# A change to a kernel

A Trainium2 kernel in raw Bass. Each change is traced through the code before it is run; then its result is given, and at the end why.

## The inputs

The reference program's inputs, by name, type and shape:

~~~text
L0_attn_x: float32 [8, 1024, 128]
L0_attn_Qw: float32 [128, 128]
L0_attn_Kw: float32 [128, 128]
L0_attn_Vw: float32 [128, 128]
L0_ffn_Wg: float32 [16, 128]
L0_ffn_bias_corr: float32 [16]
L0_ffn_W1: float32 [16, 64, 128]
L0_ffn_W2: float32 [16, 128, 64]
L0_ffn_Ws1: float32 [128, 128]
L0_ffn_Ws2: float32 [128, 128]
~~~

## The kernel

This version passes the check below. Parts that the changes do not touch are left out, as marked.

~~~python
from contextlib import ExitStack
import concourse.bass as bass
from concourse import mybir
F32 = mybir.dt.float32
F32R = mybir.dt.float32r
BF16 = mybir.dt.bfloat16
I32 = mybir.dt.int32
ALU = mybir.AluOpType
ACT = mybir.ActivationFunctionType
AX = mybir.AxisListType
P = 128
LN_EPS = 1e-5
TOPK_G = 2
TOPK = 4
N_GRP = 4
ROUTE_SCALE = 2.5
ROUTE_EPS = 1e-20
ABSENT = -3.0e38
PICKED = 3.4028234663852886e38
RSQRT_GUESS = 0x5f3759df
MASKED = -1.0e30
class FfnSems:
    def __init__(self, sem, tag):
# ... lines 24 to 27 left out
        self.xn_done = sem(tag + "xn_done")
        self.xn2_done = sem(tag + "xn2_done")
# ... lines 30 to 35 left out
        self.route = sem(tag + "route")
        self.wsum_done = sem(tag + "wsum_done")
        self.norm_done = sem(tag + "norm_done")
        self.scw_done = sem(tag + "scw_done")
        self.scwT_done = sem(tag + "scwT_done")
        self.wT_done = sem(tag + "wT_done")
# ... lines 42 to 73 left out
def macaron_kernel(nc, x, Qw, Kw, Vw, Wg, bias_corr, W1, W2, Ws1, Ws2, out):
    B, S, D = x.shape
    E, I, _ = W1.shape
    NT = B * S // P
    TG = 4
    GT = TG * P
    NG = NT // TG
    F = E * I + Ws1.shape[0]
    NCH = F // P
    NC = E * I // P
    QT = S // P
    EG = E // N_GRP
    UN = 2
    AHEAD = 4
    HB = 3
    RING = 6
    PREP = 4
    PR = 4
    PADT = QT
    assert D == P and Ws1.shape[0] == P and NCH * UN % RING == 0 and NCH * UN % HB == 0 and NG % UN == 0 and PADT >= 2 * TG
    x_v = x.rearrange("b (t p) d -> p (b t) d", p=P)
    out_v = out.rearrange("b (t p) d -> p (b t) d", p=P)
    scratch = nc.dram_tensor("scratch", [2, NG, E, GT], F32, kind="Internal").ap()
    with ExitStack() as ctx:
        def sb(name, shape, dt=F32):
            return ctx.enter_context(nc.sbuf_tensor(name, shape, dt))
        def sem(name):
            return ctx.enter_context(nc.semaphore(name))
        x_sb = sb("x_sb", [P, NT + PADT, D])
        w_raw = sb("w_raw", [P, 2 * NCH * P])
        w1_raw = w_raw[:, 0:NCH * P].rearrange("p (c n) -> p c n", n=P)
# ... lines 105 to 175 left out
        HQ = QT // 2
# ... lines 177 to 179 left out
        psum = ctx.enter_context(nc.psum_tensor("psum", [P, 8, 512], F32))
# ... lines 181 to 190 left out
        x_rest = sem("x_rest")
# ... lines 192 to 196 left out
        FF = [FfnSems(sem, "f0_"), FfnSems(sem, "f1_")]
        AT = AttentionSems(sem)
        def wait(eng, s, value):
            if not (isinstance(value, int) and value <= 0):
                eng.wait_ge(s, value)
        block = ctx.enter_context(nc.Block())
        @block.sync
        def _(sp):
# ... lines 205 to 207 left out
            sp.dma_start(w1_raw[:, 0:NC, :], w1_rows).then_inc(w1_in, 16)
            sp.dma_start(w1_raw[:, NC, :], Ws1).then_inc(w1_in, 16)
            for g in range(2, 4):
                sp.dma_start(x_sb[:, TG * g:TG * (g + 1), :], x_v[:, TG * g:TG * (g + 1), :]).then_inc(x_in[g], 16)
            sp.dma_start(x_sb[:, 4 * TG:NT, :], x_v[:, 4 * TG:NT, :]).then_inc(x_rest, 16)
            def ffn(phase):
                F = FF[phase]
                def spread(n, u):
                    sp.wait_ge(F.wT_done, n + 1)
                    row = scratch[phase, bass.ds(n, 1)].rearrange("n e t -> (n e) t")
                    sp.dma_start(row, wT[:]).then_inc(F.w_stored, 16)
                    sp.wait_ge(F.w_stored, 16 * (n + 1))
                    if not (isinstance(n, int) and n < 2):
                        sp.wait_ge(F.s_done, NCH * (n - 1) + 1)
                    for e in range(P // I):
                        src = scratch[phase, bass.ds(n, 1)].rearrange("n (c e) t -> (n e) c t", e=P // I)[e:e + 1]
                        sp.dma_start(wb[e * I:(e + 1) * I, u], src.broadcast_to([I, NC, GT])).then_inc(F.w_loaded, 16)
                def store(g):
                    sp.wait_ge(F.res_done, g + 1)
                    sp.dma_start(out_v[:, bass.ds(g * TG, TG), :], x_sb[:, bass.ds(g * TG, TG), :]).then_inc(stored, 16)
                for n in range(2 * UN):
                    spread(n, n % UN)
                    if phase == 1 and n == 2 * UN - 1:
                        store(n - 3)
                with sp.Fori(2, NG // UN) as i:
                    for u in range(UN):
                        spread(i * UN + u, u)
                        if phase == 1:
                            store(i * UN + u - 3)
                if phase == 1:
                    for g in range(NG - 3, NG):
                        store(g)
            ffn(0)
            ffn(1)
            sp.wait_ge(stored, 16 * NG)
        @block.gpsimd
        def _(pool):
# ... lines 245 to 253 left out
            nc.gpsimd.affine_select(out=earlier[:], in_=earlier[:], compare_op=ALU.is_gt, fill=0.0, base=0,
                                    pattern=[[0, TG], [1, N_GRP], [-1, N_GRP]], channel_multiplier=0).then_inc(const_done, 1)
            nc.gpsimd.memset(x_sb[:, NT:NT + PADT, :], 0.0).then_inc(const_done, 1)
            def inv_std(S_, n, tiles, readers=()):
                pool.wait_ge(S_.var_done, n + 1)
                for r in readers:
                    wait(pool, r, n)
                nc.gpsimd.tensor_tensor(rstd[:, 0:tiles], mv[:, 0:tiles, 1], neg_half[:, 0:tiles],
                                        ALU.pow).then_inc(S_.rstd_done, 1)
            def ffn(F):
                def norm_root(g):
                    pool.wait_ge(F.wsum_done, g + 1)
                    wait(pool, F.scw_done, g)
                    nc.gpsimd.tensor_tensor(wroot[:], wsum[:], neg_half[:, 0:TG], ALU.pow).then_inc(F.norm_done, 1)
                def lo_part(m, j):
                    pool.wait_ge(F.sq_done, m + 1)
                    nc.gpsimd.tensor_tensor(g_lo[:, j % RING, :], g_f[:, j % RING, :], g_hi[:, j % RING, :].bitcast(F32),
                                            ALU.subtract).then_inc(F.glo_done, 1)
                def body(i, last):
                    for u in range(UN):
                        g = i * UN + u
                        for c in range(NCH):
                            j = u * NCH + c
                            if c == 2 and not last:
                                inv_std(F, g + PREP, TG, (F.xn_done, F.xn2_done))
                            if not (last and j + AHEAD >= UN * NCH):
                                lo_part(i * (UN * NCH) + j + AHEAD, (j + AHEAD) % (UN * NCH))
                            if c == 2 and not last:
                                norm_root(g + 2)
                for n in range(3):
                    inv_std(F, n, TG, (F.xn_done, F.xn2_done))
                norm_root(0)
                inv_std(F, 3, TG, (F.xn_done, F.xn2_done))
                norm_root(1)
                for m in range(AHEAD):
                    lo_part(m, m)
                body(0, False)
                with pool.Fori(1, NG // UN - 1) as i:
                    body(i, False)
                body(NG // UN - 1, True)
            ffn(FF[0])
            with pool.Fori(0, B + 1) as n:
                inv_std(AT, n, QT)
            ffn(FF[1])
        @block.scalar
        def _(sc):
# ... lines 300 to 307 left out
            sc.dma_start(vw[:], Vw).then_inc(small_in, 16)
            def normalise(F, g, t):
                if t == 0:
                    sc.wait_ge(F.shift_done, g + 1)
                    wait(sc, F.xnT_done, g)
                ins = nc.scalar.activation(xn[:, t, :], x_sb[:, bass.ds(g * TG + t, 1), :].rearrange("p t d -> p (t d)"),
                                           ACT.Identity, bias=shift[:, t:t + 1], scale=rstd[:, t:t + 1])
                if t == TG // 2 - 1:
                    ins.then_inc(F.xn_done, 1)
            sc.wait_ge(const_done, 5)
            copy(identb[:], ident[:]).then_inc(m_copied, 1)
            for t in range(TG // 2):
                normalise(FF[0], 0, t)
            for w in range(5):
                sc.wait_ge(wt_done, w + 1)
# ... lines 323 to 325 left out
                elif w < 4:
                    copy(w2_hi[:, 4 * (w - 2):4 * (w - 2) + 4, :].rearrange("p c n -> p (c n)"), src).then_inc(wt_hi, 1)
                else:
                    copy(w1_hi[:, NC, :], src[:, 0:P])
                    copy(w2_hi[:, NC, :], src[:, P:2 * P])
# ... lines 331 to 337 left out
            def ffn(F, phase):
                def x_copy(g, u):
                    sc.wait_ge(F.xnT_done, g + 1)
                    wait(sc, F.xlo_done, g - 1)
                    wait(sc, F.lg_done, g - 1)
                    copy(x_f[:, u, :], tr_ps).then_inc(F.xf_done, 1)
                def x_hi_copy(g, u):
                    sc.wait_ge(F.xf_done, g + 1)
                    wait(sc, F.up_done, NCH * (g - 1))
                    copy(x_hi[:, u, :], x_f[:, u, :]).then_inc(F.xhi_done, 1)
                def sigmoid(g, u):
                    sc.wait_ge(F.lg_done, g + 1)
                    wait(sc, F.scw_done, g - 1)
                    nc.scalar.activation(scores[:, u].rearrange("p t e -> p (t e)"), lg_ps[:, 0:TG * E],
                                         ACT.Sigmoid).then_inc(F.sig_done, 1)
                def wT_copy(g):
                    sc.wait_ge(F.scwT_done, g + 1)
                    wait(sc, F.w_stored, 16 * g)
                    copy(wT[:], wT_ps[0:E, :]).then_inc(F.wT_done, 1)
                def oT_copy(g, u):
                    sc.wait_ge(F.down_done, NCH * (g + 1))
                    wait(sc, F.oTr_done, g)
                    copy(oT[:], o_ps[u]).then_inc(F.oT_copied, 1)
                def square(m, j):
                    sc.wait_ge(F.s_done, m + 1)
                    wait(sc, F.down_done, m + 1 - RING)
                    nc.scalar.activation(g_hi[:, j % RING, :], s_sb[:, j % RING, :], ACT.Square)
                    nc.scalar.activation(g_f[:, j % RING, :], s_sb[:, j % RING, :], ACT.Square).then_inc(F.sq_done, 1)
                def body(i, first, last):
                    for u in range(UN):
                        g = i * UN + u
                        for c in range(NCH):
                            j = u * NCH + c
                            if not (last and j + AHEAD >= UN * NCH):
                                square(i * (UN * NCH) + j + AHEAD, (j + AHEAD) % (UN * NCH))
                            if c == 0 and not (first and u == 0):
                                oT_copy(g - 1, 1 - u)
                            if c == 1 and not last:
                                x_copy(g + 3, 1 - u)
                            if c == 3 and not last:
                                sigmoid(g + 3, 1 - u)
                            if c == 4 and not last:
                                x_hi_copy(g + 2, u)
                            if c == 5 and not last:
                                wT_copy(g + 2)
                            if 6 <= c < 6 + TG // 2 and not last:
                                normalise(F, g + PREP, c - 6)
                for n in range(PREP):
                    if phase == 1 or n > 0:
                        for t in range(TG // 2):
                            normalise(F, n, t)
                    if n < 3:
                        x_copy(n, n % UN)
                        sigmoid(n, n % UN)
                    if n < 2:
                        x_hi_copy(n, n)
                    if 1 <= n <= 2:
                        wT_copy(n - 1)
                for m in range(AHEAD):
                    square(m, m)
                body(0, True, False)
                with sc.Fori(1, NG // UN - 1) as i:
                    body(i, False, False)
                body(NG // UN - 1, False, True)
                oT_copy(NG - 1, (NG - 1) % UN)
            def attention():
                A = AT
                def z_hi_copy(b, u, half):
                    sc.wait_ge(A.t_done, 2 * b + half + 1)
                    copy(z_hi[:, u, half * 512:half * 512 + 512], misc_ps).then_inc(A.zhi_done, 1)
                def q_hi_copy(b, u, half):
                    sc.wait_ge(A.q_done, 2 * b + half + 1)
                    copy(q_hi[:, u, half * 512:half * 512 + 512], misc_ps).then_inc(A.qhi_done, 1)
                def uT_copy(b, half):
                    sc.wait_ge(A.u_done, 2 * b + half + 1)
                    wait(sc, A.out_done, 2 * (b - 1) + half + 1)
                    copy(uT[:, half, :], u_ps).then_inc(A.uT_done, 1)
                def exp(b, t, u):
                    m = QT * b + t
                    sc.wait_ge(A.max_done, m + 1)
                    wait(sc, A.tp_done, m + 1 - PR)
                    w = (t + 1) * P
                    nc.scalar.activation(prob[:, t % PR, 0:w], sc_ps[t % 2][:, 0:w], ACT.Exp, bias=nmax[:, u, t:t + 1],
                                         accum_out=rsum[:, u, t:t + 1]).then_inc(A.exp_done, 1)
                def pT_copy(b, t):
                    m = QT * b + t
                    half, q0 = t // HQ, (t % HQ) * P
                    sc.wait_ge(A.tp_done, m + 1)
                    if t % HQ == 0:
                        wait(sc, A.u_done, 2 * (b - 1) + half + 1)
                    copy(pT[half][:, 0:t + 1, q0:q0 + P],
                         tp_ps[:, 0:(t + 1) * P].rearrange("p (k q) -> p k q", q=P)).then_inc(A.pT_done, 1)
                def body(i, first):
                    for u in range(UN):
                        b = i * UN + u
                        old = not (first and u == 0)
                        for t in range(QT):
                            exp(b, t, u)
                            if t >= 2:
                                pT_copy(b, t - 2)
                            elif old:
                                pT_copy(b - 1, QT + t - 2)
                            if t == 0:
                                if old:
                                    uT_copy(b - 1, 0)
                                q_hi_copy(b, u, 1)
                            if t == 3 and old:
                                uT_copy(b - 1, 1)
                            if t == 5:
                                z_hi_copy(b + 1, 1 - u, 0)
                            if t == 6:
                                z_hi_copy(b + 1, 1 - u, 1)
                            if t == 7:
                                q_hi_copy(b + 1, 1 - u, 0)
                z_hi_copy(0, 0, 0)
                z_hi_copy(0, 0, 1)
                q_hi_copy(0, 0, 0)
                body(0, True)
                with sc.Fori(1, B // UN) as i:
                    body(i, False)
                pT_copy(B - 1, QT - 2)
                uT_copy(B - 1, 0)
                pT_copy(B - 1, QT - 1)
                uT_copy(B - 1, 1)
# ... lines 462 to 465 left out
        def _(v):
# ... lines 467 to 481 left out
                    cs = slice(4 * (w - 2), 4 * (w - 2) + 4)
                    flat = lambda a: a[:, cs, :].rearrange("p c n -> p (c n)")
                    tt(flat(w2_lo), src, f32(flat(w2_hi)), ALU.subtract).then_inc(wt_free, 1)
                elif w == 4:
                    tt(w1_lo[:, NC, :], src[:, 0:P], f32(w1_hi[:, NC, :]), ALU.subtract)
                    tt(w2_lo[:, NC, :], src[:, P:2 * P], f32(w2_hi[:, NC, :]), ALU.subtract).then_inc(wt_free, 1)
            def carry(place):
                nc.vector.memset(tick[:, place:place + 1], 0.0)
            def norm_stats(S_, n, tile0, tiles):
                for t in range(tiles):
                    nc.vector.bn_stats(bn[:, t, :], x_sb[:, bass.ds(tile0 + t, 1), :].rearrange("p t d -> p (t d)")).then_inc(S_.stat, 1)
            def norm_mean(S_, n, tiles, base):
                v.wait_ge(S_.stat, base + n * (2 * tiles) + tiles)
                carry(0)
                for t in range(tiles):
                    nc.vector.bn_aggr(mv[:, t, :], bn[:, t, :]).then_inc(S_.stat, 1)
            def norm_eps(S_, n, tiles, base):
                v.wait_ge(S_.stat, base + (n + 1) * (2 * tiles))
                nc.vector.tensor_scalar(mv[:, 0:tiles, 1], mv[:, 0:tiles, 1], LN_EPS, None, ALU.add).then_inc(S_.var_done, 1)
            def norm_apply(S_, n, tile0, tiles, dst, done):
                v.wait_ge(S_.rstd_done, n + 1)
                for t in range(tiles):
                    ins = nc.vector.tensor_scalar(dst[:, t, :], x_sb[:, bass.ds(tile0 + t, 1), :].rearrange("p t d -> p (t d)"),
                                                  mv[:, t, 0:1], rstd[:, t:t + 1], ALU.subtract, ALU.mult)
                ins.then_inc(done, 1)
            F0 = FF[0]
            def ffn(F, phase):
                base = n_const if phase == 0 else 0
                STEPS = (2, 7, 4, 6, 4, 4, 5, 5, 1, 0)
                N_ROUTE = sum(STEPS)
                def norm_shift(g):
                    v.wait_ge(F.rstd_done, g + 1)
                    wait(v, F.xn_done, g)
                    wait(v, F.xn2_done, g)
                    nc.vector.scalar_tensor_tensor(shift[:], mv[:, 0:TG, 0], -1.0, rstd[:, 0:TG],
                                                   ALU.mult, ALU.mult).then_inc(F.shift_done, 1)
                def norm(g):
                    norm_stats(F, g, g * TG, TG)
                    wait(v, F.shift_done, g)
                    norm_mean(F, g, TG, base)
                    norm_eps(F, g, TG, base)
                    norm_shift(g)
                    for t in range(TG // 2, TG):
                        normalise(g, t)
                def normalise(g, t):
                    v.wait_ge(F.shift_done, g + 1)
                    wait(v, F.xnT_done, g)
                    ins = nc.vector.tensor_scalar(xn[:, t, :], x_sb[:, bass.ds(g * TG + t, 1), :].rearrange("p t d -> p (t d)"),
                                                  rstd[:, t:t + 1], shift[:, t:t + 1], ALU.mult, ALU.add)
                    if t == TG - 1:
                        ins.then_inc(F.xn2_done, 1)
                def x_lo_part(g, u):
                    v.wait_ge(F.xhi_done, g + 1)
                    tt(x_lo[:, u, :], x_f[:, u, :], f32(x_hi[:, u, :]), ALU.subtract).then_inc(F.xlo_done, 1)
                def route(g, u, part):
                    at = [g * N_ROUTE, sum(STEPS[:part])]
                    score = scores[:, u]
                    def do(ins):
                        ins.then_inc(F.route, 1)
                        at[1] += 1
                    def settled():
                        v.wait_ge(F.route, at[0] + at[1])
                    newton = (lambda: do(nc.vector.scalar_tensor_tensor(inv_u[:], inv[:], -0.5, score, ALU.mult, ALU.mult)),
                              lambda: do(tt(inv_w[:], inv_u[:], inv[:], ALU.mult)),
                              lambda: do(nc.vector.scalar_tensor_tensor(inv[:], inv_w[:], 1.5, inv[:], ALU.add, ALU.mult)))
                    if part == 0:
                        v.wait_ge(F.sig_done, g + 1)
                        wait(v, F.scw_done, g)
                        do(tt(choice[:], score, bias_bc[:].unsqueeze(1).to_broadcast([P, TG, E]), ALU.add))
                        do(nc.vector.tensor_scalar(inv[:].bitcast(I32), score.bitcast(I32), -0.5, float(RSQRT_GUESS), ALU.mult, ALU.add))
                    if part == 1:
                        settled()
                        ch = choice[:].rearrange("p t (g e) -> p (t g) e", e=EG)
                        do(tt(pair_hi[:], ch[:, :, 0:2], ch[:, :, 2:4], ALU.max))
                        do(tt(pair_lo[:], ch[:, :, 0:2], ch[:, :, 2:4], ALU.min))
                        newton[0]()
                        settled()
# ... lines 559 to 561 left out
                        newton[1]()
                    if part == 2:
                        settled()
                        do(tt(top2a[:], top2a[:], top2b[:], ALU.max))
# ... lines 566 to 568 left out
                        newton[0]()
                    if part == 3:
                        settled()
                        gj = gscore[:].unsqueeze(2).to_broadcast([P, TG, N_GRP, N_GRP])
# ... lines 573 to 580 left out
                        do(tt(beats[:], beats[:], beats_eq[:], ALU.add))
                    if part == 4:
                        settled()
                        do(nc.vector.tensor_reduce(grank[:].rearrange("p t g -> p (t g)"),
# ... lines 585 to 591 left out
                        newton[1]()
                    if part == 5:
                        settled()
                        do(nc.vector.tensor_scalar(cand[:, :, 0:E], masked[:], 0.0, None, ALU.add))
# ... lines 596 to 598 left out
                        for t in range(2):
                            do(nc.vector.max(top8[:, t, :], cand[:, t, 0:E]))
                    if part == 6:
                        for t in range(2, TG):
                            do(nc.vector.max(top8[:, t, :], cand[:, t, 0:E]))
                        do(tt(root[:], score, inv[:], ALU.mult))
                        settled()
                        do(nc.vector.tensor_copy(wanted[:, :, 0:TOPK], top8[:, :, 0:TOPK]))
                        settled()
                        carry(2)
                        do(nc.vector.match_replace(marked[:, 0, :], wanted[:, 0, :], cand[:, 0, :], PICKED))
                    if part == 7:
                        for t in range(1, TG):
                            do(nc.vector.match_replace(marked[:, t, :], wanted[:, t, :], cand[:, t, :], PICKED))
                        settled()
                        do(nc.vector.scalar_tensor_tensor(chosen[:], marked[:, :, 0:E], PICKED, score, ALU.is_ge, ALU.mult))
                        do(nc.vector.scalar_tensor_tensor(chosen_root[:], marked[:, :, 0:E], PICKED, root[:], ALU.is_ge, ALU.mult))
                    if part == 8:
                        settled()
                        do(nc.vector.tensor_reduce(wsum[:], chosen[:], AX.X, ALU.add))
                        settled()
                        nc.vector.tensor_scalar(wsum[:], wsum[:], ROUTE_EPS, 1.0 / ROUTE_SCALE,
                                                ALU.add, ALU.mult).then_inc(F.wsum_done, 1)
                    if part == 9:
                        v.wait_ge(F.norm_done, g + 1)
                        wait(v, F.scwT_done, g)
                        tt(scw[:], chosen_root[:], wroot[:].unsqueeze(2).to_broadcast([P, TG, E]),
                           ALU.mult).then_inc(F.scw_done, 1)
                    assert at[1] == sum(STEPS[:part + 1])
                def gate(g, c, m, j, u):
                    if c == 0:
                        v.wait_ge(F.w_loaded, 32 * (g + 1))
                    v.wait_ge(F.up_done, m + 1)
                    wait(v, F.sq_done, m + 1 - RING)
                    s_, h_ = s_sb[:, j % RING, :], up_ps[j % HB]
                    if c < NC:
                        ins = nc.vector.scalar_tensor_tensor(s_, h_, 0.0, wb[:, u, c, :], ALU.max, ALU.mult)
                    else:
                        ins = nc.vector.tensor_scalar(s_, h_, 0.0, None, ALU.max)
                    ins.then_inc(F.s_done, 1)
                def residual(g):
                    v.wait_ge(F.oTr_done, g + 1)
                    xs = x_sb[:, bass.ds(g * TG, TG), :].rearrange("p t d -> p (t d)")
                    nc.vector.scalar_tensor_tensor(xs, tr_ps, 0.5, xs, ALU.mult, ALU.add).then_inc(F.res_done, 1)
                def body(i, first, last):
                    for u in range(UN):
                        g = i * UN + u
                        for c in range(NCH):
                            j = u * NCH + c
                            m = i * (UN * NCH) + j
                            if j + AHEAD < UN * NCH:
                                gate(g + (c + AHEAD) // NCH, (c + AHEAD) % NCH, m + AHEAD, j + AHEAD, (j + AHEAD) // NCH)
                            elif not last:
                                gate(g + 1, (c + AHEAD) % NCH, m + AHEAD, (j + AHEAD) % (UN * NCH), 0)
                            if not last:
                                if c == 0:
                                    if phase == 0 and first and u == 0:
                                        v.wait_ge(x_rest, 16)
                                    norm_stats(F, g + PREP, (g + PREP) * TG, TG)
                                if c == 1:
                                    wait(v, F.shift_done, g + PREP)
                                    norm_mean(F, g + PREP, TG, base)
                                if c == 2:
                                    norm_eps(F, g + PREP, TG, base)
                                if c == 4:
                                    norm_shift(g + PREP)
                                if 6 <= c < 6 + TG // 2:
                                    normalise(g + PREP, c - 6 + TG // 2)
                                if c == 5:
                                    x_lo_part(g + 2, u)
                                for part in ((6,), (7,), (8,), (), (9,), (), (), (), ())[c]:
                                    route(g + 2, u, part)
                                for part in ((), (), (), (), (0,), (1,), (2,), (3,), (4, 5))[c]:
                                    route(g + 3, 1 - u, part)
                            if c == 4 and not (first and u == 0):
                                residual(g - 1)
                if phase == 0:
                    v.wait_ge(x_in[0], 16)
                else:
                    v.wait_ge(AT.fin_done, 2 * B)
                norm(0)
                if phase == 0:
                    for w in range(5):
                        lo_parts(w)
# ... lines 683 to 685 left out
                x_lo_part(0, 0)
                if phase == 0:
                    v.wait_ge(x_in[2], 16)
                norm(2)
                x_lo_part(1, 1)
                for part in range(10):
                    route(0, 0, part)
                if phase == 0:
                    v.wait_ge(x_in[3], 16)
                norm(3)
                for part in range(10):
                    route(1, 1, part)
                for part in range(6):
                    route(2, 0, part)
                for c in range(AHEAD):
                    gate(0, c, c, c, 0)
                if phase == 0:
                    v.wait_ge(m_hi_done, 1)
                    tt(m_lo[:], m_f[:], f32(m_hi[:]), ALU.subtract).then_inc(m_ready, 1)
                body(0, True, False)
                with v.Fori(1, NG // UN - 1) as i:
                    body(i, False, False)
                body(NG // UN - 1, False, True)
                residual(NG - 1)
            def attention():
                A = AT
                def z_lo_part(b, u, half):
                    v.wait_ge(A.zhi_done, 2 * b + half + 1)
                    cs = slice(half * 512, half * 512 + 512)
                    tt(z_lo[:, u, cs], misc_ps, f32(z_hi[:, u, cs]), ALU.subtract).then_inc(A.zlo_done, 1)
                def q_lo_part(b, u, half):
                    v.wait_ge(A.qhi_done, 2 * b + half + 1)
                    cs = slice(half * 512, half * 512 + 512)
                    tt(q_lo[:, u, cs], misc_ps, f32(q_hi[:, u, cs]), ALU.subtract).then_inc(A.qlo_done, 1)
                def row_max(b, t, u):
                    v.wait_ge(A.sc_done, QT * b + t + 1)
                    nc.vector.tensor_reduce(nmax[:, u, t:t + 1], sc_ps[t % 2][:, 0:(t + 1) * P], AX.X, ALU.max,
                                            negate=True).then_inc(A.max_done, 1)
                def norm(b, u):
                    wait(v, A.u_done, 2 * (b - 1))
                    norm_stats(A, b, b * QT, QT)
                    norm_mean(A, b, QT, 0)
                    norm_eps(A, b, QT, 0)
                    norm_apply(A, b, b * QT, QT, zn[:, u], A.zn_done)
                def finish(b, u, half):
                    v.wait_ge(A.exp_done, QT * b + HQ * (half + 1))
                    nc.vector.reciprocal(rinv[:, half, :], rsum[:, u, half * HQ:(half + 1) * HQ]).then_inc(A.rinv_done, 1)
                    v.wait_ge(A.rinv_done, 2 * b + half + 1)
                    v.wait_ge(A.out_done, 2 * b + half + 1)
                    for t in range(HQ):
                        xs = x_sb[:, bass.ds(b * QT + half * HQ + t, 1), :].rearrange("p t d -> p (t d)")
                        ins = nc.vector.scalar_tensor_tensor(xs, misc_ps[:, t * P:(t + 1) * P], rinv[:, half, t:t + 1], xs,
                                                             ALU.mult, ALU.add)
                    ins.then_inc(A.fin_done, 1)
                def body(i, first):
                    for u in range(UN):
                        b = i * UN + u
                        old = not (first and u == 0)
                        for t in range(QT):
                            row_max(b, t, u)
                            if t == 0:
                                q_lo_part(b, u, 1)
                            if t == 2 and old:
                                finish(b - 1, 1 - u, 0)
                            if t == 3:
                                norm(b + 1, 1 - u)
                            if t == 4 and old:
                                finish(b - 1, 1 - u, 1)
                            if t == 5:
                                z_lo_part(b + 1, 1 - u, 0)
                            if t == 6:
                                z_lo_part(b + 1, 1 - u, 1)
                            if t == 7:
                                q_lo_part(b + 1, 1 - u, 0)
                v.wait_ge(FF[0].res_done, NG)
                norm(0, 0)
                z_lo_part(0, 0, 0)
                z_lo_part(0, 0, 1)
                q_lo_part(0, 0, 0)
                body(0, True)
                with v.Fori(1, B // UN) as i:
                    body(i, False)
                finish(B - 1, (B - 1) % UN, 0)
                finish(B - 1, (B - 1) % UN, 1)
# ... lines 770 to 773 left out
        def _(pe):
            mm = nc.tensor.matmul
            def split3(out_, l_hi, l_lo, r_hi, r_lo, start=True, stop=True):
                mm(out_, l_hi, r_hi, start=start, stop=False)
                mm(out_, l_hi, r_lo, start=False, stop=False)
                return mm(out_, l_lo, r_hi, start=False, stop=stop)
            pe.wait_ge(const_done, 5)
            pe.wait_ge(w1_in, 32)
            for w in range(6):
# ... lines 783 to 794 left out
                elif w == 4:
                    srcs = [w1_raw[:, NC, :], w2_raw[:, NC, :], qk_raw[:, 0, :], qk_raw[:, 1, :]]
                else:
                    srcs = []
                    nc.tensor.transpose(dst[:, 0:E], wg_raw[:], ident[0:E, 0:E]).then_inc(wt_done, 1)
# ... lines 800 to 808 left out
            def ffn(F):
                def xn_transpose(g):
                    pe.wait_ge(F.xn_done, g + 1)
                    pe.wait_ge(F.xn2_done, g + 1)
                    wait(pe, F.xf_done, g)
                    wait(pe, F.res_done, g - 4)
                    for t in range(TG):
                        ins = nc.tensor.transpose(tr_ps[:, t * P:(t + 1) * P], xn[:, t, :], ident[:])
                    ins.then_inc(F.xnT_done, 1)
                def logits(g, u):
                    pe.wait_ge(F.xf_done, g + 1)
                    wait(pe, F.sig_done, g)
                    for t in range(TG):
                        ins = mm(lg_ps[:, t * E:(t + 1) * E], x_f[:, u, t * P:(t + 1) * P], wgT[:], start=True, stop=True)
                    ins.then_inc(F.lg_done, 1)
                def w_transpose(g):
                    pe.wait_ge(F.scw_done, g + 1)
                    wait(pe, F.wT_done, g)
                    for t in range(TG):
                        ins = nc.tensor.transpose(wT_ps[0:E, t * P:(t + 1) * P], scw[:, t, :], ident[:])
                    ins.then_inc(F.scwT_done, 1)
                def up(g, c, m, j, u):
                    if c == 0:
                        pe.wait_ge(F.xlo_done, g + 1)
                    wait(pe, F.s_done, m + 1 - HB)
                    split3(up_ps[j % HB], w1_hi[:, c, :], w1_lo[:, c, :], x_hi[:, u, :], x_lo[:, u, :]).then_inc(F.up_done, 1)
                def down(g, c, m, j, u):
                    pe.wait_ge(F.glo_done, m + 1)
                    if c == 0:
                        wait(pe, F.oT_copied, g - 1)
                    split3(o_ps[u], w2_hi[:, c, :], w2_lo[:, c, :], g_hi[:, j % RING, :], g_lo[:, j % RING, :],
                           start=(c == 0), stop=(c == NCH - 1)).then_inc(F.down_done, 1)
                def o_transpose(g, copied):
                    pe.wait_ge(F.oT_copied, g + 1)
                    pe.wait_ge(F.xf_done, copied)
                    wait(pe, F.res_done, g)
                    for t in range(TG):
                        ins = nc.tensor.transpose(tr_ps[:, t * P:(t + 1) * P], oT[:, t * P:(t + 1) * P], ident[:])
                    ins.then_inc(F.oTr_done, 1)
                def body(i, first, last):
                    for u in range(UN):
                        g = i * UN + u
                        for c in range(NCH):
                            j = u * NCH + c
                            m = i * (UN * NCH) + j
                            if j + AHEAD < UN * NCH:
                                up(g + (c + AHEAD) // NCH, (c + AHEAD) % NCH, m + AHEAD, j + AHEAD, (j + AHEAD) // NCH)
                            elif not last:
                                up(g + 1, (c + AHEAD) % NCH, m + AHEAD, (j + AHEAD) % (UN * NCH), 0)
                            if c == 0 and not last:
                                xn_transpose(g + 3)
                            if c == 2 and not last:
                                logits(g + 3, 1 - u)
                            if c == 5 and not last:
                                w_transpose(g + 2)
                            if c == 3 and not (first and u == 0):
                                o_transpose(g - 1, NG + 1 if last else g + PREP)
                            down(g, c, m, j, u)
                for n in range(3):
                    xn_transpose(n)
                    logits(n, n % UN)
                    if 1 <= n <= 2:
                        w_transpose(n - 1)
                for c in range(AHEAD):
                    up(0, c, c, c, 0)
                body(0, True, False)
                with pe.Fori(1, NG // UN - 1) as i:
                    body(i, False, False)
                body(NG // UN - 1, False, True)
                o_transpose(NG - 1, NG + 1)
            def attention():
                A = AT
                def z_transpose(b, u, half):
                    if half == 0:
                        pe.wait_ge(A.zn_done, b + 1)
                        wait(pe, A.fin_done, 2 * (b - 1))
                        wait(pe, A.qlo_done, 2 * b)
                    else:
                        pe.wait_ge(A.zlo_done, 2 * b + 1)
                    for t in range(HQ):
                        ins = nc.tensor.transpose(misc_ps[:, t * P:(t + 1) * P], zn[:, u, half * HQ + t, :], ident[:])
                    ins.then_inc(A.t_done, 1)
                def q_product(b, u, half):
                    if half == 0:
                        pe.wait_ge(A.zlo_done, 2 * b + 2)
                    else:
                        pe.wait_ge(A.qlo_done, 2 * b + 1)
                    cs = slice(half * 512, half * 512 + 512)
                    split3(misc_ps, m_hi[:], m_lo[:], z_hi[:, u, cs], z_lo[:, u, cs]).then_inc(A.q_done, 1)
                def score(b, t, u):
                    if t % HQ == 0:
                        pe.wait_ge(A.qlo_done, 2 * b + t // HQ + 1)
                    wait(pe, A.exp_done, QT * b + t - 1)
                    dst = sc_ps[t % 2]
                    w = (t + 1) * P
                    qs = slice(t * P, (t + 1) * P)
                    for c0 in range(0, w, 512):
                        c1 = min(c0 + 512, w)
                        ins = split3(dst[:, c0:c1], q_hi[:, u, qs], q_lo[:, u, qs], z_hi[:, u, c0:c1], z_lo[:, u, c0:c1],
                                     stop=(c1 < w))
                    mm(dst[:, t * P:w], identb[:], maskb[:], start=False, stop=True).then_inc(A.sc_done, 1)
                def prob_transpose(b, t):
                    m = QT * b + t
                    pe.wait_ge(A.exp_done, m + 1)
                    wait(pe, A.pT_done, m)
                    for k in range(t + 1):
                        ins = nc.tensor.transpose(tp_ps[:, k * P:(k + 1) * P], prob[:, t % PR, k * P:(k + 1) * P], ident[:])
                    ins.then_inc(A.tp_done, 1)
                def mix(b, u, half, k0, k1):
                    last = (half + 1) * HQ
                    if k0 == 0:
                        pe.wait_ge(A.pT_done, QT * b + last)
                        wait(pe, A.uT_done, 2 * b + half)
                    for k in range(k0, k1):
                        q0 = max(0, k - half * HQ) * P
                        ins = mm(u_ps[:, q0:], zn[:, u, k, :], pT[half][:, k, q0:], start=(k == 0), stop=(k == last - 1))
                    if k1 == last:
                        ins.then_inc(A.u_done, 1)
                def values(b, half):
                    pe.wait_ge(A.uT_done, 2 * b + half + 1)
                    if half == 0:
                        wait(pe, A.qlo_done, min(2 * b + 4, 2 * B + 1) if isinstance(b, int) else 2 * b + 4)
                    else:
                        pe.wait_ge(A.fin_done, 2 * b + 1)
                    for t in range(HQ):
                        ins = mm(misc_ps[:, t * P:(t + 1) * P], uT[:, half, t * P:(t + 1) * P], vw[:], start=True, stop=True)
                    ins.then_inc(A.out_done, 1)
                def body(i, first):
                    for u in range(UN):
                        b = i * UN + u
                        old = not (first and u == 0)
                        for t in range(QT):
                            score(b, t, u)
                            if t >= 2:
                                prob_transpose(b, t - 2)
                            elif old:
                                prob_transpose(b - 1, QT + t - 2)
                            if t == 0:
                                q_product(b, u, 1)
                            if t == 1 and old:
                                values(b - 1, 0)
                            if t == 2 and old:
                                mix(b - 1, 1 - u, 1, 0, 3)
                            if t == 3 and old:
                                mix(b - 1, 1 - u, 1, 3, QT)
                            if t == 4 and old:
                                values(b - 1, 1)
                            if t == 5:
                                z_transpose(b + 1, 1 - u, 0)
                            if t == 6:
                                z_transpose(b + 1, 1 - u, 1)
                            if t == 7:
                                q_product(b + 1, 1 - u, 0)
                                mix(b, u, 0, 0, HQ)
                pe.wait_ge(m_ready, 1)
                pe.wait_ge(FF[0].res_done, NG)
                z_transpose(0, 0, 0)
                z_transpose(0, 0, 1)
# ... lines 967 to 980 left out
_INS = ["L0_attn_x", "L0_attn_Qw", "L0_attn_Kw", "L0_attn_Vw", "L0_ffn_Wg", "L0_ffn_bias_corr", "L0_ffn_W1", "L0_ffn_W2",
        "L0_ffn_Ws1", "L0_ffn_Ws2"]
def kernel(**inputs):
# ... lines 984 to 989 left out
    for name in _INS:
        a = _np.ascontiguousarray(inputs[name])
        arrays[f"in_{name}"] = a
        args.append(nc.dram_tensor(f"in_{name}", a.shape, _mybir.dt.from_np(a.dtype), kind="ExternalInput").ap())
    shape = inputs["L0_attn_x"].shape
    args.append(nc.dram_tensor("out", shape, _mybir.dt.float32, kind="ExternalOutput").ap())
# ... lines 996 to 999 left out
~~~

## The check

Each version is built for the chip and then run in the instruction-level simulator with its race detector on. The run must end, and the outputs must be finite and agree with the reference within bounds. A version can fail by a data race, a semaphore race, a deadlock, NaN or inf, wrong values, a read of memory that it has not written, or a refusal by the build. The simulator fills memory that was never written with NaN and refuses most reads of bytes that still belong to an earlier tile. The race detector takes semaphore waits and drains, with what follows from them, as order. Queue order serves between TensorE's matmuls and transposes, except in the row-tile case below; on another engine it does not order a compute instruction's write after an earlier compute instruction's read, whatever the distance. It also counts as data races, when nothing orders them, two engines on one PSUM bank and 32-partition quadrant, reads included; two matmuls from different row tiles of one tiling mode into one bank and quadrant; and two Pool instructions in which different Q7 cores both read or both write the same 16 partitions, the cores being counted from each operand's start partition. A wait on an engine's compute instruction covers its earlier compute instructions. Most reads of SBUF or PSUM bytes last written under another tensor's name are refused, padding included.

## Change 1, to the kernel above

~~~diff
--- before.py
+++ after.py
@@ -89,8 +89,8 @@
     RING = 6
     PREP = 4
     PR = 4
-    PADT = QT
-    assert D == P and Ws1.shape[0] == P and NCH * UN % RING == 0 and NCH * UN % HB == 0 and NG % UN == 0 and PADT >= 2 * TG
+    PADT = 3 * TG
+    assert D == P and Ws1.shape[0] == P and NCH * UN % RING == 0 and NCH * UN % HB == 0 and NG % UN == 0 and PADT >= QT
     x_v = x.rearrange("b (t p) d -> p (b t) d", p=P)
     out_v = out.rearrange("b (t p) d -> p (b t) d", p=P)
     scratch = nc.dram_tensor("scratch", [2, NG, E, GT], F32, kind="Internal").ap()
@@ -274,12 +274,12 @@
                         g = i * UN + u
                         for c in range(NCH):
                             j = u * NCH + c
+                            if c == 1 and not last:
+                                inv_std(F, g + PREP, TG, (F.xn_done, F.xn2_done))
                             if c == 2 and not last:
-                                inv_std(F, g + PREP, TG, (F.xn_done, F.xn2_done))
+                                norm_root(g + 2)
                             if not (last and j + AHEAD >= UN * NCH):
                                 lo_part(i * (UN * NCH) + j + AHEAD, (j + AHEAD) % (UN * NCH))
-                            if c == 2 and not last:
-                                norm_root(g + 2)
                 for n in range(3):
                     inv_std(F, n, TG, (F.xn_done, F.xn2_done))
                 norm_root(0)
@@ -368,26 +368,26 @@
                         g = i * UN + u
                         for c in range(NCH):
                             j = u * NCH + c
+                            if c == 0 and not (first and u == 0):
+                                oT_copy(g - 1, 1 - u)
+                            if c == 3 and not last:
+                                sigmoid(g + 3, 1 - u)
+                            if 4 <= c < 4 + TG // 2 and not last:
+                                normalise(F, g + PREP, c - 4)
+                            if c == 6 and not last:
+                                x_hi_copy(g + 2, u)
+                            if c == 7 and not last:
+                                wT_copy(g + 2)
+                            if c == 8 and not last:
+                                x_copy(g + PREP, u)
                             if not (last and j + AHEAD >= UN * NCH):
                                 square(i * (UN * NCH) + j + AHEAD, (j + AHEAD) % (UN * NCH))
-                            if c == 0 and not (first and u == 0):
-                                oT_copy(g - 1, 1 - u)
-                            if c == 1 and not last:
-                                x_copy(g + 3, 1 - u)
-                            if c == 3 and not last:
-                                sigmoid(g + 3, 1 - u)
-                            if c == 4 and not last:
-                                x_hi_copy(g + 2, u)
-                            if c == 5 and not last:
-                                wT_copy(g + 2)
-                            if 6 <= c < 6 + TG // 2 and not last:
-                                normalise(F, g + PREP, c - 6)
                 for n in range(PREP):
                     if phase == 1 or n > 0:
                         for t in range(TG // 2):
                             normalise(F, n, t)
+                    x_copy(n, n % UN)
                     if n < 3:
-                        x_copy(n, n % UN)
                         sigmoid(n, n % UN)
                     if n < 2:
                         x_hi_copy(n, n)
@@ -488,7 +488,7 @@
             def carry(place):
                 nc.vector.memset(tick[:, place:place + 1], 0.0)
             def norm_stats(S_, n, tile0, tiles):
-                for t in range(tiles):
+                for t in tiles:
                     nc.vector.bn_stats(bn[:, t, :], x_sb[:, bass.ds(tile0 + t, 1), :].rearrange("p t d -> p (t d)")).then_inc(S_.stat, 1)
             def norm_mean(S_, n, tiles, base):
                 v.wait_ge(S_.stat, base + n * (2 * tiles) + tiles)
@@ -516,7 +516,7 @@
                     nc.vector.scalar_tensor_tensor(shift[:], mv[:, 0:TG, 0], -1.0, rstd[:, 0:TG],
                                                    ALU.mult, ALU.mult).then_inc(F.shift_done, 1)
                 def norm(g):
-                    norm_stats(F, g, g * TG, TG)
+                    norm_stats(F, g, g * TG, range(TG))
                     wait(v, F.shift_done, g)
                     norm_mean(F, g, TG, base)
                     norm_eps(F, g, TG, base)
@@ -652,25 +652,23 @@
                                 gate(g + 1, (c + AHEAD) % NCH, m + AHEAD, (j + AHEAD) % (UN * NCH), 0)
                             if not last:
                                 if c == 0:
-                                    if phase == 0 and first and u == 0:
-                                        v.wait_ge(x_rest, 16)
-                                    norm_stats(F, g + PREP, (g + PREP) * TG, TG)
-                                if c == 1:
                                     wait(v, F.shift_done, g + PREP)
                                     norm_mean(F, g + PREP, TG, base)
-                                if c == 2:
                                     norm_eps(F, g + PREP, TG, base)
-                                if c == 4:
+                                if c == 1:
+                                    norm_stats(F, g + PREP + 1, (g + PREP + 1) * TG, range(2))
+                                if c == 3:
+                                    norm_stats(F, g + PREP + 1, (g + PREP + 1) * TG, range(2, TG))
                                     norm_shift(g + PREP)
-                                if 6 <= c < 6 + TG // 2:
-                                    normalise(g + PREP, c - 6 + TG // 2)
-                                if c == 5:
+                                if 3 <= c < 3 + TG // 2:
+                                    normalise(g + PREP, c - 3 + TG // 2)
+                                if c == 7:
                                     x_lo_part(g + 2, u)
-                                for part in ((6,), (7,), (8,), (), (9,), (), (), (), ())[c]:
+                                for part in ((7,), (8,), (), (), (9,), (), (), (), ())[c]:
                                     route(g + 2, u, part)
-                                for part in ((), (), (), (), (0,), (1,), (2,), (3,), (4, 5))[c]:
+                                for part in ((), (), (), (0,), (1,), (2,), (3,), (4,), (5, 6))[c]:
                                     route(g + 3, 1 - u, part)
-                            if c == 4 and not (first and u == 0):
+                            if c == 2 and not (first and u == 0):
                                 residual(g - 1)
                 if phase == 0:
                     v.wait_ge(x_in[0], 16)
@@ -695,8 +693,11 @@
                 norm(3)
                 for part in range(10):
                     route(1, 1, part)
-                for part in range(6):
+                for part in range(7):
                     route(2, 0, part)
+                if phase == 0:
+                    v.wait_ge(x_rest, 16)
+                norm_stats(F, PREP, PREP * TG, range(TG))
                 for c in range(AHEAD):
                     gate(0, c, c, c, 0)
                 if phase == 0:
@@ -723,7 +724,7 @@
                                             negate=True).then_inc(A.max_done, 1)
                 def norm(b, u):
                     wait(v, A.u_done, 2 * (b - 1))
-                    norm_stats(A, b, b * QT, QT)
+                    norm_stats(A, b, b * QT, range(QT))
                     norm_mean(A, b, QT, 0)
                     norm_eps(A, b, QT, 0)
                     norm_apply(A, b, b * QT, QT, zn[:, u], A.zn_done)
@@ -855,18 +856,19 @@
                                 up(g + (c + AHEAD) // NCH, (c + AHEAD) % NCH, m + AHEAD, j + AHEAD, (j + AHEAD) // NCH)
                             elif not last:
                                 up(g + 1, (c + AHEAD) % NCH, m + AHEAD, (j + AHEAD) % (UN * NCH), 0)
-                            if c == 0 and not last:
-                                xn_transpose(g + 3)
+                            if c == 1 and not (first and u == 0):
+                                o_transpose(g - 1, NG + 2 if last else g + PREP)
                             if c == 2 and not last:
                                 logits(g + 3, 1 - u)
-                            if c == 5 and not last:
+                            if c == 6 and not last:
                                 w_transpose(g + 2)
-                            if c == 3 and not (first and u == 0):
-                                o_transpose(g - 1, NG + 1 if last else g + PREP)
+                            if c == 7 and not last:
+                                xn_transpose(g + PREP)
                             down(g, c, m, j, u)
-                for n in range(3):
+                for n in range(PREP):
                     xn_transpose(n)
-                    logits(n, n % UN)
+                    if n < 3:
+                        logits(n, n % UN)
                     if 1 <= n <= 2:
                         w_transpose(n - 1)
                 for c in range(AHEAD):
@@ -875,7 +877,7 @@
                 with pe.Fori(1, NG // UN - 1) as i:
                     body(i, False, False)
                 body(NG // UN - 1, False, True)
-                o_transpose(NG - 1, NG + 1)
+                o_transpose(NG - 1, NG + 2)
             def attention():
                 A = AT
                 def z_transpose(b, u, half):
~~~

### Trace

1. The hunks, in order.
 - Header: `PADT` goes from `QT` to `3 * TG`; the assert becomes `PADT >= QT`. This sizes `x_sb` and the Pool memset.
 - Pool body: `inv_std(g+4)` moves to c=1 and `norm_root(g+2)` to before c=2's `lo_part` (`rstd`, `wroot`).
 - Scalar body: `square` goes last in each trip. `normalise` is at c=4,5, `x_hi_copy` at 6, `wT_copy` at 7, and `x_copy(g+4, u)` at 8. The prologue gains `x_copy(3, 1)`.
 - Vector stats: `norm_stats` takes a range, and both `norm` callers pass one.
 - Vector body: `norm_mean` and `norm_eps` at c=0, stats of g+5 at c=1 and 3, `norm_shift` at c=3, `normalise` at c=3,4, `x_lo_part` at 7. Route parts are 7, 8, 9 of g+2 at c=0, 1, 4, and parts 0 to 6 of g+3 at c=3 to 8. `residual` is at c=2.
 - Vector prologue: `route(2)` runs parts 0 to 6, then the `x_rest` wait, then stats of group 4.
 - Tensor: `o_transpose` at c=1, `w_transpose` at 6, `xn_transpose(g+4)` at 7. The prologue gains `xn_transpose(3)`, and the final count is NG+2.

2. Shapes. `ch[:, :, 2:4]` suggests EG=4 and E=16. The `w_loaded` step of 32 gives P//I=2, so I=64. Then NC=8 and NCH=9, which agrees with nine-entry part tuples. UN*NCH=18 divides by RING=6 and HB=3. `PR` and the attention halves fit QT=8, so PADT=12 and the assert holds. `x_sb` grows by 4 tiles of 512 bytes, 2 KiB per partition. The total cannot be formed because declarations are left out.

3. Does any read pass the padded end? The last non-last body has g=NG-3, so stats reach g+5=NG+2, which is tiles NT+8 to NT+11. The memset covers NT to NT+11. Attention's norm of b=B reads 8 tiles from NT. Both are inside.

4. Are the `stat` counts still right? Four `norm` calls give base+32, and the prologue stats of group 4 make 36. At g=0, c=0, `norm_mean(4)` waits for base + 4*8 + 4 = 36. Its four `bn_aggr` make 40, and `norm_eps` waits for 5*8=40. Stats(5) add 4 for 44, and at g=1 the wait is 44. The wait for 40 also places the `bn_aggr` reads before stats(5) overwrite `bn`, so there is no write-after-read gap. In phase 0 the leftover stats(NG+2) precede attention's `bn` writes, with `v.wait_ge(FF[0].res_done, NG)` between them; that wait on a later Vector instruction covers them.

5. Could stats(4) read `x_sb` before it loads? In phase 0, `v.wait_ge(x_rest, 16)` stands directly before them. In phase 1, `v.wait_ge(AT.fin_done, 2 * B)` stands earlier.

6. `mv` and `rstd`. `norm_mean(g+4)` waits `shift_done >= g+4`, so shift(g+3) has read `mv` and, through its `rstd_done` wait, Pool has too. Pool's `inv_std(g+4)` waits `xn_done` and `xn2_done` for g+4, the last readers of `rstd`. Can Pool reach it? Only `lo_part` of c=0 lies before it, needing gate m+4, which Vector issues first at c=0. The order holds.

7. Prologue of the tensor and scalar queues. `xn_transpose(3)` follows `w_transpose(1)`, which waits `scw_done >= 2`. Vector reaches that in `route(1,1,9)`, after `norm(3)`. `norm(3)` needs `xnT_done >= 3`, which PE signals before `w_transpose(1)`. `x_copy(3)` waits `xnT_done` 4, `xlo_done` 2 and `lg_done` 2, all available. No cycle here.

8. `tr_ps` sharing. At g=1, c=1, `o_transpose(0)` waits `xf_done >= 5`, which `x_copy(4)` supplies at g=0, c=8. `xn_transpose(5)` at g=1, c=7 waits `res_done >= 1`, which `residual(0)` supplies at g=1, c=2. At the end, xf counts reach NG+2, since x_copy of NG+1 is the last. This matches the new constant.

9. The route parts. In old body g, c=4 ran part 9 of g+2 and then, through the second loop, part 0 of g+3. Now the first tuple is `((7,), (8,), (), (), (9,), ...)` and the second is `((), (), (), (0,), (1,), ...)`. Part 0 of g+3 is issued at c=3, one trip before part 9 of g+2. Does part 0 depend on part 9? Its code begins `v.wait_ge(F.sig_done, g + 1)` and `wait(v, F.scw_done, g)`, with the argument being g+3.

10. Numbers for g=0. The prologue runs `route(0, 0, part)` and `route(1, 1, part)` for all ten parts. Part 9 alone carries `.then_inc(F.scw_done, 1)`, so `scw_done` is 2. `route(2, 0, part)` now covers `range(7)`, parts 0 to 6, with no part 9; its part 0 waits for 2 and passes. In the body, c=0 runs part 7 and c=1 part 8 of group 2. At c=3, `route(3, 1, 0)` waits `scw_done >= 3`. The helper skips a wait only for an int not above 0, so this one is emitted. The third increment is part 9 of group 2, at c=4 on this same Vector queue.

11. Can another engine supply it? The printed lines increment `scw_done` nowhere else: Pool waits on it in `norm_root`, Scalar in `sigmoid`, PE in `w_transpose`. The omitted route lines lie in parts 1 to 5, none of which runs between the wait and part 9. The Vector queue is strict FIFO and the wait stands ahead in its instruction stream, so part 9 never issues.

12. Is the wait reached at all? Before it at c=3 come gate m+7, stats of group 5, `norm_shift(4)` and `normalise(4, 2)`. `norm_shift(4)` needs `rstd_done` 5, given by Pool at c=1. `normalise(4, 2)` waits `xnT_done >= 4`, given by PE's prologue `xn_transpose(3)`. The gate needs `up_done` 8, `sq_done` 2 and `w_loaded` 32. `up` of m=7 is PE at c=3, behind `down` of 0 to 2, whose `glo_done` 3 Pool supplies in its prologue, and `logits(3)`, fed by `xf_done` 4. Even if some earlier wait stalled, the outcome would again be a hang. Once Vector stops, gates cease, and Scalar, Pool, PE and the DMA queue stop behind it.

13. Weighing. The counts, padding and PSUM handovers traced close. The self-wait at g=0, c=3 holds on every schedule: Vector waits for a third `scw_done` that only its own later part 9 can give. No certain race or refusal was found ahead of it; space remains unsummed. The forecast is a deadlock in the first body of phase 0.

Verdict before the run: it deadlocks (chance of passing: 2 in 100).

### Result

The version deadlocked.

~~~text
DeadlockException: Deadlock detected!
simulate(): machine quiescent with 13 timeline(s) still parked — deadlock:
  Core 0: DVE waits for an instruction of its own.
  The program has branches, so an instruction said to be still to come may never run.
  Core 0: DVE is stuck at I-2304 (TensorTensor, kernel.py:550): f0_scw_done (Sem133) is 2 and must be >= 3. DVE I-2314 (TensorTensor, kernel.py:625) would add 1, but comes 7 instructions after this wait, on the same engine; 3 more instructions would add to it.
  Core 0: SP is stuck at I-70 (DMACopy, kernel.py:218): f0_wT_done (Sem135) is 2 and must be >= 3. ACT I-830 (Activation, kernel.py:300) would add 1, but comes 13 instructions after I-813, where ACT is stuck; 3 more instruct
~~~

## Trying a fix

Steps 10 and 11 found this fault. On the DVE line, `f0_scw_done` is 2 and must be 3. I-2304 is `route(3, 1, 0)` and I-2314 is part 9 of group 2. The SP line, `f0_wT_done` 2 against 3, is a consequence and is cut.

~~~diff
--- before.py
+++ after.py
@@ -665,5 +665,5 @@
                                 if c == 7:
                                     x_lo_part(g + 2, u)
-                                for part in ((7,), (8,), (), (), (9,), (), (), (), ())[c]:
+                                for part in ((7,), (8,), (), (9,), (), (), (), (), ())[c]:
                                     route(g + 2, u, part)
                                 for part in ((), (), (), (0,), (1,), (2,), (3,), (4,), (5, 6))[c]:
~~~

Part 9 of g+2 now precedes part 0 of g+3 at c=3, so `scw_done` reaches g+3 first. Its own `norm_done` wait needs Pool's c=2 `norm_root`, fed by part 8 at c=1, and gates up to m+6 are out by then. `scwT_done` g+2 comes from the previous body. No count or space changes. The risk is a race or handover fault that the deadlock hid, perhaps over left-out tensors; the traced handovers make a pass likely. Chance of passing: 86 in 100.

The patched version passed the check.

The run confirms the one-line reorder on every simulated handover; the patched version was not run on a chip. It cures the fault: part 9 is now issued before the wait that needs it. One detail of the try holds only from the second group on: at g=0 `scwT_done` 2 comes from PE's prologue, by `w_transpose(0)` and `w_transpose(1)`, not from a previous body. It gives up one trip of slack between Pool's `norm_root` at c=2 and part 9, and no line that the change moved is taken back. The code shows another place, part 0 of g+3 back at c=4, at the price of packing the later parts closer.

## Why change 1 failed

The deciding rule comes from the code and the message: a wait cannot be met by a later instruction of its own queue. The Trainium skill's PSUM page calls VectorE's queue strict FIFO, so a chip would hang too (not run). In the passing kernel both parts stood at c=4, and the g+2 loop, written first, issued part 9 before part 0. The patch restores that order at c=3.

The trace in hindsight. The forecast was right, and by the true cause. Steps 9 to 11 decided it, and they hold.

One detail in step 12 is false: "The gate needs `up_done` 8, `sq_done` 2 and `w_loaded` 32". The gate at c=3 is gate c=7, and the `w_loaded` wait stands under `if c == 0`, so it belongs to the first gate of each group only. The other two numbers recount correctly, and the finding does not depend on the third.

Step 11 names left-out route lines, but shows that they lie in parts 1 to 5, outside the interval. The result settles that the run reaches this wait. The space sum left open in steps 2 and 13 stopped neither this build nor that of the patched version, whose pass also bears out that the deadlock hid no second fault that the check finds.

To carry over. When pipeline steps of different groups move to new trips of one engine's loop, recount each semaphore that the engine both waits on and increments. Where no other engine can supply the needed increment, check that it is issued before the wait, in the first trip after the prologue and in every later one.
